# A change to a kernel

A Trainium2 kernel in raw Bass. Each change is traced through the code before it is run; then its result is given, and at the end why.

## The inputs

From the reference program:

~~~python
kernel_name = 'mk_prb_d1_jaxref_r4_488456'
_drawn_inputs = setup_inputs
def setup_inputs(seed: int=0):
    np.random.seed(seed)
    _w = jnp.asarray
    def _L0_attn_setup():
        import jax, jax.numpy as jnp
        import numpy as np
        B, L, D = (4, 1024, 256)
        LN_EPS = 1e-05
        SCAN_EPS = 1e-08
        key = jax.random.key(seed)
        ks = jax.random.split(key, 5)
        s = 1.0 / np.sqrt(D)
        return {'X': jax.random.normal(ks[0], (B, L, D), dtype=jnp.float32), 'Wa': jax.random.normal(ks[1], (D, D), dtype=jnp.float32) * s, 'ba': jnp.zeros((D,), dtype=jnp.float32), 'Wb': jax.random.normal(ks[2], (D, D), dtype=jnp.float32) * s, 'bb': jnp.zeros((D,), dtype=jnp.float32), 'Wc': jax.random.normal(ks[3], (D, D), dtype=jnp.float32) * s, 'bc': jnp.zeros((D,), dtype=jnp.float32), 'gamma': jnp.ones((D,), dtype=jnp.float32), 'beta': jnp.zeros((D,), dtype=jnp.float32), 'h0': jax.random.normal(ks[4], (1, D), dtype=jnp.float32)}
    _L0_attn_in = _L0_attn_setup()
    def _L0_ffn_setup():
        import jax, jax.numpy as jnp
        import numpy as np
        EMB = 256
        FF = 4 * EMB
        def _ternary(w):
            scale = jnp.maximum(jnp.mean(jnp.abs(w)), 1e-08)
            w_t = jnp.clip(jnp.round(w / scale), -1.0, 1.0)
            return w + jax.lax.stop_gradient(w_t - w)
        key = jax.random.key(seed)
        kx, k1, k2, kb1, kb2 = jax.random.split(key, 5)
        x = jax.random.normal(kx, (4, 512, EMB), dtype=jnp.float32)
        lim1 = 1.0 / np.sqrt(EMB)
        lim2 = 1.0 / np.sqrt(FF)
        W1 = jax.random.uniform(k1, (FF, EMB), jnp.float32, -lim1, lim1)
        b1 = jax.random.uniform(kb1, (FF,), jnp.float32, -lim1, lim1)
        W2 = jax.random.uniform(k2, (EMB, FF), jnp.float32, -lim2, lim2)
        b2 = jax.random.uniform(kb2, (EMB,), jnp.float32, -lim2, lim2)
        return {'x': x, 'W1': W1, 'b1': b1, 'W2': W2, 'b2': b2}
    _L0_ffn_in = _L0_ffn_setup()
    _d = {'L0_attn_X': _L0_attn_in['X'], 'L0_attn_Wa': _L0_attn_in['Wa'], 'L0_attn_ba': _L0_attn_in['ba'], 'L0_attn_Wb': _L0_attn_in['Wb'], 'L0_attn_bb': _L0_attn_in['bb'], 'L0_attn_Wc': _L0_attn_in['Wc'], 'L0_attn_bc': _L0_attn_in['bc'], 'L0_attn_gamma': _L0_attn_in['gamma'], 'L0_attn_beta': _L0_attn_in['beta'], 'L0_attn_h0': _L0_attn_in['h0'], 'L0_ffn_W1': _L0_ffn_in['W1'], 'L0_ffn_b1': _L0_ffn_in['b1'], 'L0_ffn_W2': _L0_ffn_in['W2'], 'L0_ffn_b2': _L0_ffn_in['b2']}
    _x0 = _d['L0_attn_X']
    _d['L0_attn_X'] = jax.random.normal(jax.random.fold_in(jax.random.key(seed), 1), (4, 1024, 256), dtype=_x0.dtype)
    del _x0
    return _d
def setup_inputs(seed=0):
    import zlib
    import numpy as np
    out = dict(_drawn_inputs(seed))
    spreads = {'L0_attn_ba': (0.0, 0.8),
     'L0_attn_bb': (0.0, 2.0),
     'L0_attn_bc': (0.0, 2.0),
     'L0_attn_gamma': (1.0, 0.6),
     'L0_attn_beta': (0.0, 0.8)}
    factors = {'L0_attn_Wa': 8.0,
     'L0_attn_Wb': 8.0,
     'L0_attn_Wc': 8.0,
     'L0_attn_h0': 39.373,
     'L0_ffn_b1': 24.272,
     'L0_ffn_b2': 64.0}
    for name, (base, spread) in spreads.items():
        noise = np.random.default_rng([zlib.crc32(name.encode()), seed]).standard_normal(out[name].shape)
        drawn = base * np.exp(spread * noise) if base else spread * noise
        out[name] = jnp.asarray(drawn.astype(out[name].dtype))
    for name, factor in factors.items():
        out[name] = (out[name] * factor).astype(out[name].dtype)
    return out
~~~

## The kernel

This version passes the check below. Parts that the changes do not touch are left out, as marked.

~~~python
from contextlib import ExitStack
import concourse.bass as bass
from concourse import mybir
P = 128
ALU = mybir.AluOpType
ACT = mybir.ActivationFunctionType
AXIS = mybir.AxisListType
F32 = mybir.dt.float32
F16 = mybir.dt.float16
LN_EPS = 1e-5
SCAN_EPS = 1e-8
TERNARY_EPS = 1e-8
ROW_SCALE = 2.0**10
WEIGHT_SCALE = 2.0**6
PROJ_SCALE = ROW_SCALE * WEIGHT_SCALE
LOG_FLOOR = 2.0**-63
ROUNDER = 1.5 * 2.0**23
G_BUFFERS = 4
PIECES = 4
def build(nc, X, Wa, ba, Wb, bb, Wc, bc, gamma, beta, h0, W1, b1, W2, b2, out):
    TILES, L, D = X.shape
    FF = W1.shape[0]
    SUBS = L // P
    KB = D // P
    FB = FF // P
    HALF = L // 2
    HSUBS = SUBS // 2
    NPROJ = 3 * KB
    BN = 6
    PAIRS = SUBS // 2
    assert L == 1024 and KB == 2 and FB == 8 and D == 2 * P and FF == L and TILES >= 3
    PROJ_BIAS, STATE0, B2, B1 = 0, NPROJ, NPROJ + KB, NPROJ + 2 * KB
    NPAR = B1 + FB
    x_rows = X.rearrange("b (s p) d -> p b s d", p=P)
    out_rows = out.rearrange("b (s p) d -> p b s d", p=P)
    with ExitStack() as ctx:
        def sb(name, shape, dt=F32):
            return ctx.enter_context(nc.sbuf_tensor(name, shape, dt))
        def sem(name):
            return ctx.enter_context(nc.semaphore(name))
        slot = [ctx.enter_context(nc.psum_tensor(f"slot{i}", [P, L], F32)) for i in range(4)]
# ... lines 42 to 48 left out
        x_hi = sb("x_hi", [P, SUBS, KB, P], F16)
# ... lines 50 to 52 left out
        gate = [sb(f"gate{i}", [P, KB, L]) for i in range(2)]
        keep = sb("keep", [P, KB, L])
        state = sb("state", [P, KB, L])
# ... lines 56 to 70 left out
        averager = sb("averager", [P, P])
        log_floor = sb("log_floor", [P, 1])
        gamma_rows = sb("gamma_rows", [KB, P])
        beta_rows = sb("beta_rows", [P, D])
        beta_terms = sb("beta_terms", [P, NPROJ, D], F16)
        beta_sums = sb("beta_sums", [P, NPROJ])
        par_rows = sb("par_rows", [NPAR, P])
        par = sb("par", [P, NPAR])
        bias_proj = sb("bias_proj", [P, NPROJ])
        bias_scaled = sb("bias_scaled", [P, NPROJ])
        gamma_scaled = sb("gamma_scaled", [P, KB])
        state0_scaled = sb("state0_scaled", [P, KB])
        abs_sums = sb("abs_sums", [P, 2])
        scales = sb("scales", [P, 2])
        per_scale = sb("per_scale", [P, 2])
# ... lines 86 to 89 left out
        w2T = sb("w2T", [P, FB, D], F16)
        def flat(t, a, b):
            return t[:, a:b, :].rearrange("p a b -> p (a b)")
        w_proj = flat(gelu, 0, 2)[:, 0:NPROJ * D].rearrange("p (j d) -> p j d", d=D)
        w1_rows = flat(g_hi, 0, 4).bitcast(F32)
        w1_tern = flat(g_lo, 0, 2)
        magnitudes = flat(g_lo, 4, 6)
        w2_rows = flat(gate[1], 0, 2)
        w2_tern = flat(g_lo, 6, 8)
        piece_loaded = [sem(f"piece_loaded{i}") for i in range(PIECES)]
        x_loaded = [sem(f"x_loaded{i}") for i in range(TILES)]
        gamma_loaded = sem("gamma_loaded")
        beta_loaded = sem("beta_loaded")
        par_loaded = sem("par_loaded")
        proj_loaded = [sem(f"proj_loaded{i}") for i in range(3)]
        w1_loaded = sem("w1_loaded")
        w2_loaded = sem("w2_loaded")
        out_stored = sem("out_stored")
        pool_consts = sem("pool_consts")
# ... lines 109 to 112 left out
        par_turned = sem("par_turned")
        par_ready = sem("par_ready")
        proj_turned = sem("proj_turned")
        proj_hi = sem("proj_hi")
        proj_lo = sem("proj_lo")
        beta_summed = sem("beta_summed")
        bias_summed = sem("bias_summed")
        bias_ready = sem("bias_ready")
        abs_summed = sem("abs_summed")
        mean_abs = sem("mean_abs")
        mean_floored = sem("mean_floored")
# ... lines 124 to 142 left out
        x_turned = sem("x_turned")
        x_hi_first = sem("x_hi_first")
        x_lo_first = sem("x_lo_first")
# ... lines 146 to 155 left out
        decay_done = sem("decay_done")
        log_done = sem("log_done")
        keep_done = sem("keep_done")
        in_summed = sem("in_summed")
        read_summed = sem("read_summed")
        term_done = sem("term_done")
        state_done = sem("state_done")
# ... lines 163 to 171 left out
        def tile_rows(t, first, n):
            at = (t * SUBS + first) * D
            return rows[:, at:at + n * D]
        def gate_slot(t, e):
            return slot[e] if t == 0 else slot[2 + e]
        in_slot, read_slot = slot[2], slot[3]
        x_turn_slot = (slot[3], slot[1])
        def pair_sums(i):
            return slot[i // 2][:, i % 2 * HALF:(i % 2 + 1) * HALF]
        @block.sync
        def _(sp):
# ... lines 183 to 208 left out
            def turn_x_hi(t):
                turn_x_part(t, x_hi_rows, x_hi, x_hi_made, x_hi_turned)
            def turn_x_lo(t):
                turn_x_part(t, x_lo_rows, x_lo, x_lo_made, x_lo_turned)
# ... lines 213 to 231 left out
            for t in range(TILES):
                for i in range(PAIRS):
                    store(t, i)
                if t + 2 < TILES:
                    turn_z(t + 2)
                    turn_x_hi(t + 2)
                    turn_x_lo(t + 2)
            sp.wait_ge(out_stored, 16 * PAIRS * TILES)
        @block.gpsimd
        def _(pool):
            nc.gpsimd.memset(ident[:], 0.0).then_inc(ident_started, 1)
            pool.wait_ge(ident_started, 1)
            nc.gpsimd.affine_select(out=ident[:], in_=ident[:], compare_op=ALU.not_equal, fill=1.0,
                                    base=0, pattern=[[-1, P]], channel_multiplier=1).then_inc(ident_made, 1)
            nc.gpsimd.memset(minus_half[:], -0.5).then_inc(pool_consts, 1)
            nc.gpsimd.memset(averager[:], 1.0 / (FF * D)).then_inc(pool_consts, 1)
            nc.gpsimd.memset(log_floor[:], LOG_FLOOR).then_inc(pool_consts, 1)
            def norm_rsqrts(t, c, done):
                pool.wait_ge(moments_done, done)
                nc.gpsimd.tensor_tensor(rsqrts[:, t, :, c], with_eps[:, t, :, c], minus_half[:, :, c],
                                        ALU.pow).then_inc(rsqrts_done, 1)
            def second_norm(t):
# ... lines 254 to 260 left out
                for s in range(SUBS):
                    nc.gpsimd.tensor_scalar(zn[:, s, :], tile_rows(t, s, 1), minus_mean[:, t, s:s + 1],
                                            rsqrts[:, t, 1, s:s + 1], ALU.add, ALU.mult).then_inc(zn_done, 1)
            def residuals(t):
                pool.wait_ge(shifts_done, 4 * t + 4)
# ... lines 266 to 314 left out
        def _(act):
            act.dma_start(gamma_rows[:], gamma.rearrange("(k p) -> k p", p=P)).then_inc(gamma_loaded, 16)
            act.dma_start(w_proj[:, 0:KB, :], Wa.rearrange("(k p) d -> p k d", p=P)).then_inc(proj_loaded[0], 16)
            act.dma_start(beta_rows[:], beta.rearrange("(a d) -> a d", a=1).broadcast_to([P, D])
                          ).then_inc(beta_loaded, 16)
            for at, v in ((PROJ_BIAS, ba), (PROJ_BIAS + KB, bb), (PROJ_BIAS + 2 * KB, bc),
                          (STATE0, h0.rearrange("a d -> (a d)")), (B2, b2), (B1, b1)):
                n = v.shape[0] // P
                act.dma_start(par_rows[at:at + n, :], v.rearrange("(k p) -> k p", p=P)).then_inc(par_loaded, 16)
            act.wait_ge(pool_consts, 3)
            nc.scalar.activation(table_probe[:], log_floor[:], ACT.Sigmoid)
            def high_weights(src, j0, j1, n):
                act.wait_ge(proj_turned, n)
                width = (j1 - j0) * P
                for k in range(KB):
                    nc.scalar.activation(w_hi[:, k, j0 * P:j1 * P], src[:, k * width:(k + 1) * width], ACT.Copy,
                                         scale=gamma_scaled[:, k:k + 1]).then_inc(proj_hi, 1)
            def high_first(h, turned, src, dst, done):
                act.wait_ge(turned, h + 1)
                nc.scalar.activation(dst[:, h * HSUBS:(h + 1) * HSUBS].rearrange("p s k q -> p (s k q)"), src[:], ACT.Copy,
                                     scale=ROW_SCALE).then_inc(done, 1)
            def magnitude_sums(m, w, loaded):
                act.wait_ge(loaded, 16)
                if m:
                    act.wait_ge(abs_summed, m)
                nc.scalar.activation(magnitudes, w, ACT.Abs, accum_out=abs_sums[:, m:m + 1]).then_inc(abs_summed, 1)
            act.wait_ge(gamma_ready, 1)
            high_weights(slot[0], 0, KB, 1)
            high_first(0, z_turned, slot[2], z_hi[0], z_hi_first)
# ... lines 344 to 347 left out
            def gates(t):
                for e in range(KB):
                    act.wait_ge(gate_summed, KB * t + e + 1)
                    if t == 1:
                        act.wait_ge(w2_ternary, 2)
                    if t >= 2:
                        act.wait_ge(state_done, KB * (t - 2) + e + 1)
                    nc.scalar.activation(gate[t % 2][:, e, :], gate_slot(t, e)[:], ACT.Sigmoid, bias=bias_proj[:, e:e + 1],
                                         scale=1.0 / PROJ_SCALE).then_inc(gate_done, 1)
            def logs(t):
                for e in range(KB):
                    act.wait_ge(decay_done, KB * t + e + 1)
                    nc.scalar.activation(keep[:, e, :], keep[:, e, :], ACT.Ln, bias=log_floor[:, 0:1],
                                         scale=1.0 / SCAN_EPS).then_inc(log_done, 1)
            def keeps(t):
                for e in range(KB):
                    act.wait_ge(log_done, KB * t + e + 1)
                    nc.scalar.activation(keep[:, e, :], keep[:, e, :], ACT.Sigmoid).then_inc(keep_done, 1)
            def high_z(t):
                act.wait_ge(zn_done, SUBS * t + SUBS)
                if t >= 2:
                    act.wait_ge(z_hi_turned, 16 * (t - 1))
                nc.scalar.activation(z_hi_rows[:], zn[:].rearrange("p s d -> p (s d)"), ACT.Copy,
                                     scale=ROW_SCALE).then_inc(z_hi_made, 1)
            def high_x(t):
                act.wait_ge(xn_done, SUBS * t + SUBS)
                if t >= 2:
                    act.wait_ge(x_hi_turned, 16 * (t - 1))
                    act.wait_ge(x_lo_made, t - 1)
                nc.scalar.activation(x_hi_rows[:], xn[:].rearrange("p s d -> p (s d)"), ACT.Copy,
                                     scale=ROW_SCALE).then_inc(x_hi_made, 1)
            def g_high(t, f):
                act.wait_ge(gelu_done, FB * t + f + 1)
                if t >= 1 and f == 0:
                    act.wait_ge(down_summed, PAIRS * t)
                nc.scalar.copy(g_hi[:, f, :], gelu[:, f % G_BUFFERS, :]).then_inc(g_hi_done, 1)
            def mixed(t, e):
                act.wait_ge(read_done, KB * t + e + 1)
                nc.scalar.activation(state[:, e, :], state[:, e, :], ACT.Identity, bias=par[:, B2 + e:B2 + e + 1],
                                     scale=1.0 / (PROJ_SCALE * PROJ_SCALE)).then_inc(mixed_done, 1)
            act.wait_ge(bias_summed, 1)
            gates(0)
            high_first(0, x_turned, x_turn_slot[0], x_hi, x_hi_first)
            logs(0)
            high_first(1, x_turned, x_turn_slot[1], x_hi, x_hi_first)
            keeps(0)
            act.wait_ge(beta_summed, NPROJ)
            for t in range(TILES):
                for f in range(FB):
                    act.wait_ge(up_summed, FB * t + f + 1)
                    n = FB * t + f - G_BUFFERS + 1
                    if n > 0:
                        act.wait_ge(g_lo_done, n)
                    nc.scalar.activation(gelu[:, f % G_BUFFERS, :], slot[f % 2][:], ACT.Gelu,
                                         bias=par[:, B1 + f:B1 + f + 1], scale=1.0 / ROW_SCALE).then_inc(gelu_done, 1)
                    if f >= 1:
                        g_high(t, f - 1)
                    if t == 0 and f == 2:
                        high_z(1)
                    if t + 1 < TILES and f == (5 if t == 0 else 2):
                        high_x(t + 1)
                    if f == 4:
                        mixed(t, 0)
                g_high(t, FB - 1)
                mixed(t, 1)
                if t + 1 < TILES:
                    gates(t + 1)
                    logs(t + 1)
                    keeps(t + 1)
                if t + 2 < TILES:
                    high_z(t + 2)
        @block.tensor
        def _(pe):
            def half_subs(half):
                return slice(half * HSUBS, (half + 1) * HSUBS)
            def turn_weights(dst, i0, i1):
                n = (i1 - i0) * KB
                for i in range(i0, i1):
                    pe.wait_ge(proj_loaded[i], 16)
                for k in range(KB):
                    for j in range(n):
                        mm = nc.tensor.transpose(dst[:, (k * n + j) * P:(k * n + j + 1) * P],
                                                 w_proj[:, i0 * KB + j, k * P:(k + 1) * P], ident[:])
                mm.then_inc(proj_turned, 1)
            def turn_half(h, src, dst, turned):
                for s in range(HSUBS):
                    for k in range(KB):
                        mm = nc.tensor.transpose(dst[:, (s * KB + k) * P:(s * KB + k + 1) * P],
                                                 src[:, h * HSUBS + s, k * P:(k + 1) * P], ident[:])
                mm.then_inc(turned, 1)
            def average_magnitude(m, dst):
                pe.wait_ge(abs_summed, m + 1)
                nc.tensor.matmul(dst, averager[:], abs_sums[:, m:m + 1], start=True, stop=True).then_inc(mean_abs, 1)
            def project(t, dst, j):
                hi, lo = z_hi[t % 2], z_lo[t % 2]
                passes = [(w, z, k) for w, z in ((w_hi, hi), (w_lo, hi), (w_hi, lo)) for k in range(KB)]
                for n, (w, z, k) in enumerate(passes):
                    for half in range(2):
                        c = slice(half * HALF, (half + 1) * HALF)
                        mm = nc.tensor.matmul(dst[:, c], w[:, k, j * P:(j + 1) * P], z[:, half_subs(half), k, :],
                                              start=(n == 0), stop=(n == len(passes) - 1))
                return mm
            def project_gates_half(h):
                for e in range(KB):
                    c = slice(h * HALF, (h + 1) * HALF)
                    for n, (w, z) in enumerate(((w_hi, z_hi[0]), (w_lo, z_hi[0]), (w_hi, z_lo[0]))):
                        if n == 2:
                            pe.wait_ge(z_lo_first, h + 1)
                        for k in range(KB):
                            mm = nc.tensor.matmul(slot[e][:, c], w[:, k, e * P:(e + 1) * P], z[:, half_subs(h), k, :],
                                                  start=(n == 0 and k == 0), stop=(n == 2 and k == KB - 1))
                    if h == 1:
                        mm.then_inc(gate_summed, 1)
            def keep_warm(n):
                still = averager[:].bitcast(F16)
                for _ in range(n):
                    nc.tensor.matmul(slot[3][:, 0:D], still[:, 0:P], still, start=True, stop=True)
            pe.wait_ge(ident_made, 1)
            pe.wait_ge(gamma_loaded, 16)
            nc.tensor.transpose(slot[0][:, HALF:HALF + KB], gamma_rows[:], ident[0:KB, 0:KB]).then_inc(gamma_turned, 1)
            pe.wait_ge(pool_consts, 2)
            keep_warm(16)
            turn_weights(slot[0], 0, 1)
            keep_warm(8)
            pe.wait_ge(par_loaded, 16 * 6)
            nc.tensor.transpose(slot[1][:, 0:NPAR], par_rows[:], ident[0:NPAR, 0:NPAR]).then_inc(par_turned, 1)
            pe.wait_ge(rsqrts_done, 1)
            keep_warm(12)
            for h in range(2):
                pe.wait_ge(zn_done, HSUBS * (h + 1))
                turn_half(h, zn, slot[2 + h], z_turned)
            pe.wait_ge(proj_lo, KB)
            pe.wait_ge(par_ready, 1)
            pe.wait_ge(z_hi_first, 1)
            project_gates_half(0)
            turn_weights(slot[2], 1, 3)
            pe.wait_ge(z_hi_first, 2)
            pe.wait_ge(z_lo_first, 2)
            average_magnitude(0, slot[3][:, 0:1])
            project_gates_half(1)
            pe.wait_ge(xn_done, HSUBS)
            pe.wait_ge(mean_floored, 1)
            turn_half(0, xn, x_turn_slot[0], x_turned)
            pe.wait_ge(proj_lo, 2 * KB)
            project(0, in_slot, KB).then_inc(in_summed, 1)
            pe.wait_ge(gate_done, 1)
            average_magnitude(1, slot[0][:, HALF:HALF + 1])
            pe.wait_ge(x_lo_first, 1)
            project(0, read_slot, 2 * KB).then_inc(read_summed, 1)
            pe.wait_ge(gate_done, 2)
            pe.wait_ge(xn_done, SUBS)
            turn_half(1, xn, x_turn_slot[1], x_turned)
            def up(t, f):
                if f < 2:
                    if t == 0:
                        pe.wait_ge(w1_turned, 32)
                        pe.wait_ge(x_lo_first, 2)
                        if f == 0:
                            pe.wait_ge(decay_done, KB)
                            pe.wait_ge(mean_floored, 2)
                    else:
                        pe.wait_ge(x_hi_turned, 16 * t)
                        pe.wait_ge(x_lo_turned, 16 * t)
                        pe.wait_ge(out_done, PAIRS * (t - 1) + 2 * (f + 1))
                else:
                    pe.wait_ge(gelu_done, FB * t + f - 1)
                dst = slot[f % 2]
                for k in range(KB):
                    for n, xs in enumerate((x_hi, x_lo)):
                        for half in range(2):
                            c = slice(half * HALF, (half + 1) * HALF)
                            mm = nc.tensor.matmul(dst[:, c], w1T[:, f, k, :], xs[:, half_subs(half), k, :],
                                                  start=(k == 0 and n == 0), stop=(k == KB - 1 and n == 1))
                mm.then_inc(up_summed, 1)
            def turn_mixed(s):
                for e in range(KB):
# ... lines 524 to 527 left out
            def down(s, f, g):
                return nc.tensor.matmul(pair_sums(s // 2)[:, s % 2 * D:(s % 2 + 1) * D], g[:, f, s * P:(s + 1) * P],
                                        w2T[:, f, :], start=(g is g_hi and f == 0 and s % 2 == 0), stop=False,
                                        skip_group_check=True)
            def project_in(t, e):
                if e == 0:
                    pe.wait_ge(decay_done, KB * t + KB)
                else:
                    pe.wait_ge(state_done, KB * t + 1)
                project(t, in_slot, KB + e).then_inc(in_summed, 1)
            def project_read(t, e):
                if e == 0:
                    pe.wait_ge(gate_done, KB * t + 2)
                else:
                    pe.wait_ge(read_done, KB * t + 1)
                project(t, read_slot, 2 * KB + e).then_inc(read_summed, 1)
            def project_gates(t):
                pe.wait_ge(z_hi_turned, 16 * t)
                pe.wait_ge(z_lo_turned, 16 * t)
                for e in range(KB):
                    pe.wait_ge((state_done, read_done)[e], KB * t)
                    project(t, gate_slot(t, e), e).then_inc(gate_summed, 1)
            for t in range(TILES):
                for f in range(FB):
# ... lines 552 to 556 left out
                    elif f == (3 if t == 0 else 5):
                        project_in(t, 1)
                        project_read(t, 1)
                if t < TILES - 1:
                    project_gates(t + 1)
                if t == 0:
                    pe.wait_ge(w2_turned, 16 * KB)
# ... lines 564 to 566 left out
                        pe.wait_ge(g_hi_done, FB * t + f + 1)
                        for s in range(h * HSUBS, (h + 1) * HSUBS):
                            down(s, f, g_hi)
                pe.wait_ge(g_lo_done, FB * t + FB)
                for s in range(SUBS):
                    for f in range(FB):
                        down(s, f, g_lo)
# ... lines 574 to 576 left out
                    if s % 2 == 1:
                        mm.then_inc(down_summed, 1)
        @block.vector
        def _(dve):
            ALL = slice(0, SUBS)
            def statistics(t, s0=0, s1=SUBS):
                for s in range(s0, s1):
                    if t == 0:
                        if s % (SUBS // PIECES) == 0:
                            dve.wait_ge(piece_loaded[s // (SUBS // PIECES)], 16)
                    elif s == 0:
                        dve.wait_ge(x_loaded[t], 16)
                    nc.vector.bn_stats(bn[:, s, :], tile_rows(t, s, 1)).then_inc(bn_done, 1)
            def moments(t, g, done, c=ALL):
                dve.wait_ge(bn_done, done)
                nc.vector.tensor_tensor(mean_gap[:, c], bn[:, c, 1], bn[:, c, 4], ALU.subtract).then_inc(halves_done, 1)
                nc.vector.tensor_tensor(mean_sum[:, c], bn[:, c, 1], bn[:, c, 4], ALU.add).then_inc(halves_done, 1)
                nc.vector.tensor_tensor(square_sum[:, c], bn[:, c, 2], bn[:, c, 5], ALU.add).then_inc(halves_done, 1)
                dve.wait_ge(halves_done, 4 * g + 1)
                nc.vector.scalar_tensor_tensor(gap_square[:, c], mean_gap[:, c], 0.25, mean_gap[:, c],
                                               ALU.mult, ALU.mult).then_inc(halves_done, 1)
                dve.wait_ge(halves_done, 4 * g + 2)
                nc.vector.tensor_scalar(minus_mean[:, t, c], mean_sum[:, c], -0.5, None,
                                        ALU.mult).then_inc(moments_done, 1)
                dve.wait_ge(halves_done, 4 * g + 4)
                nc.vector.scalar_tensor_tensor(var[:, t, c], square_sum[:, c], 1.0 / D, gap_square[:, c],
                                               ALU.mult, ALU.add).then_inc(moments_done, 1)
                dve.wait_ge(moments_done, 4 * g + 2)
                nc.vector.tensor_scalar(with_eps[:, t, 0, c], var[:, t, c], LN_EPS, None,
                                        ALU.add).then_inc(moments_done, 1)
                dve.wait_ge(moments_done, 4 * g + 3)
                nc.vector.scalar_tensor_tensor(with_eps[:, t, 1, c], with_eps[:, t, 0, c], LN_EPS, var[:, t, c],
                                               ALU.mult, ALU.add).then_inc(moments_done, 1)
            def norm(dst, which, t, s, done):
                nc.vector.tensor_scalar(dst[:, s, :], tile_rows(t, s, 1), minus_mean[:, t, s:s + 1],
                                        rsqrts[:, t, which, s:s + 1], ALU.add, ALU.mult).then_inc(done, 1)
            def shifts(t):
                dve.wait_ge(rsqrts_done, t + 2)
                nc.vector.tensor_scalar(growth[:, t, :], rsqrts[:, t, 0, :], 1.0, None, ALU.add).then_inc(shifts_done, 1)
                nc.vector.tensor_tensor(shift[:, t, :], minus_mean[:, t, :], rsqrts[:, t, 0, :],
                                        ALU.mult).then_inc(shifts_done, 1)
                dve.wait_ge(shifts_done, 4 * t + 1)
                nc.vector.reciprocal(per_growth[:, t, :], growth[:, t, :]).then_inc(shifts_done, 1)
                dve.wait_ge(shifts_done, 4 * t + 3)
                nc.vector.tensor_tensor(shift[:, t, :], shift[:, t, :], per_growth[:, t, :],
                                        ALU.mult).then_inc(shifts_done, 1)
            def first_norm(t):
                dve.wait_ge(rsqrts_done, t + 2)
                if t == 1:
                    dve.wait_ge(x_turned, 2)
                else:
                    dve.wait_ge(x_hi_made, t - 1)
                    dve.wait_ge(x_lo_made, t - 1)
                for s in range(SUBS):
                    norm(xn, 0, t, s, xn_done)
            def low_weights(src, j0, j1, n):
                width = (j1 - j0) * P
                for k in range(KB):
                    dve.wait_ge(proj_hi, n + (KB if width < HALF else k + 1))
                    nc.vector.scalar_tensor_tensor(w_lo[:, k, j0 * P:j1 * P], src[:, k * width:(k + 1) * width],
                                                   gamma_scaled[:, k:k + 1], w_hi[:, k, j0 * P:j1 * P],
                                                   ALU.mult, ALU.subtract).then_inc(proj_lo, 1)
            def low_first(h, hi, lo, src, hi_done, done):
                dve.wait_ge(hi_done, h + 1)
                c = slice(h * HSUBS, (h + 1) * HSUBS)
                nc.vector.scalar_tensor_tensor(lo[:, c].rearrange("p s k q -> p (s k q)"), src[:], ROW_SCALE,
                                               hi[:, c].rearrange("p s k q -> p (s k q)"),
                                               ALU.mult, ALU.subtract).then_inc(done, 1)
            def low_rows(lo, hi, of, made, made_count, turned, turned_count, done):
                dve.wait_ge(made, made_count)
                if turned_count > 0:
                    dve.wait_ge(turned, turned_count)
                nc.vector.scalar_tensor_tensor(lo[:], of[:].rearrange("p s d -> p (s d)"), ROW_SCALE, hi[:],
                                               ALU.mult, ALU.subtract).then_inc(done, 1)
            def low_z(t):
                low_rows(z_lo_rows, z_hi_rows, zn, z_hi_made, t, z_lo_turned, 16 * (t - 1), z_lo_made)
            def low_x(t):
                dve.wait_ge(xn_done, SUBS * t + SUBS)
                low_rows(x_lo_rows, x_hi_rows, xn, x_hi_made, t, x_lo_turned, 16 * (t - 1), x_lo_made)
            def beta_dots(j0, j1):
                for j in range(j0, j1):
                    if j % KB == 0:
                        dve.wait_ge(proj_loaded[j // KB], 16)
                    nc.vector.scalar_tensor_tensor(beta_terms[:, j, :], w_proj[:, j, :], 1.0, beta_rows[:],
                                                   ALU.mult, ALU.mult,
                                                   accum_out=beta_sums[:, j:j + 1]).then_inc(beta_summed, 1)
            def biases(n, j0, j1):
                dve.wait_ge(beta_summed, j1)
                dve.wait_ge(par_ready, 1)
                nc.vector.tensor_tensor(bias_proj[:, j0:j1], beta_sums[:, j0:j1], par[:, PROJ_BIAS + j0:PROJ_BIAS + j1],
                                        ALU.add).then_inc(bias_summed, 1)
                if n == 1:
                    dve.wait_ge(bias_summed, 2)
                    nc.vector.tensor_scalar(bias_scaled[:, j0:j1], bias_proj[:, j0:j1], PROJ_SCALE, None,
                                            ALU.mult).then_inc(bias_ready, 1)
            def scale(m, mean):
                dve.wait_ge(mean_abs, m + 1)
                nc.vector.tensor_scalar(scales[:, m:m + 1], mean, TERNARY_EPS, None, ALU.max).then_inc(mean_floored, 1)
                dve.wait_ge(mean_floored, m + 1)
                nc.vector.reciprocal(per_scale[:, m:m + 1], scales[:, m:m + 1]).then_inc(scale_ready, 1)
            def place_zero(t):
                dve.wait_ge(gate_done, KB * t + 1)
                nc.vector.memset(gate_slot(t, 0)[:, 0:1], 0.0).then_inc(zero_placed, 1)
                dve.wait_ge(zero_placed, t + 1)
            def decay(t, e):
                dve.wait_ge(gate_done, KB * t + e + 1)
                if t >= 1:
                    dve.wait_ge(term_done, KB * (t - 1) + e + 1)
                nc.vector.tensor_tensor_scan(keep[:, e, :], gate[t % 2][:, e, :],
                                             gate_slot(t, 0)[:, 0:1].broadcast_to([P, L]), 1.0,
                                             ALU.mult, ALU.add).then_inc(decay_done, 1)
            def term(t, e):
                n = KB * t + e + 1
                dve.wait_ge(in_summed, n)
                dve.wait_ge(keep_done, n)
                nc.vector.scalar_tensor_tensor(in_slot[:], in_slot[:], bias_scaled[:, KB + e:KB + e + 1],
                                               keep[:, e, :], ALU.add, ALU.mult).then_inc(term_done, 1)
            def advance(t, e):
                n = KB * t + e + 1
                dve.wait_ge(term_done, n)
                if t >= 1:
                    dve.wait_ge(down_summed, PAIRS * t)
                nc.vector.tensor_tensor_scan(state[:, e, :], gate[t % 2][:, e, :], in_slot[:],
                                             state0_scaled[:, e:e + 1], ALU.mult, ALU.add).then_inc(state_done, 1)
            def read(t, e):
                n = KB * t + e + 1
                dve.wait_ge(state_done, n)
                dve.wait_ge(read_summed, n)
                nc.vector.scalar_tensor_tensor(state[:, e, :], read_slot[:],
                                               bias_scaled[:, 2 * KB + e:2 * KB + e + 1], state[:, e, :],
                                               ALU.add, ALU.mult).then_inc(read_done, 1)
            def finish(t, i):
                dve.wait_ge(down_summed, PAIRS * t + i + 1)
                dve.wait_ge(residual_done, SUBS * t + 2 * i + 2)
                r = tile_rows(t, 2 * i, 2)
                nc.vector.tensor_tensor(r, pair_sums(i), r, ALU.add).then_inc(out_done, 1)
            dve.wait_ge(gamma_turned, 1)
            nc.vector.tensor_scalar(gamma_scaled[:], slot[0][:, HALF:HALF + KB], WEIGHT_SCALE, None,
                                    ALU.mult).then_inc(gamma_ready, 1)
            for h in range(2):
                statistics(0, h * HSUBS, (h + 1) * HSUBS)
# ... lines 718 to 721 left out
                    norm(zn, 1, 0, s, zn_done)
                if h == 0:
                    low_weights(slot[0], 0, KB, 0)
            dve.wait_ge(par_turned, 1)
            nc.vector.tensor_copy(par[:], slot[1][:, 0:NPAR]).then_inc(par_ready, 1)
            low_first(0, z_hi[0], z_lo[0], slot[2], z_hi_first, z_lo_first)
            dve.wait_ge(beta_loaded, 16)
            beta_dots(0, KB)
            low_first(1, z_hi[0], z_lo[0], slot[3], z_hi_first, z_lo_first)
            biases(0, 0, KB)
            scale(0, slot[3][:, 0:1])
            low_weights(slot[2], KB, NPROJ, KB)
            place_zero(0)
            decay(0, 0)
            low_first(0, x_hi, x_lo, x_turn_slot[0], x_hi_first, x_lo_first)
            scale(1, slot[0][:, HALF:HALF + 1])
            decay(0, 1)
            low_first(1, x_hi, x_lo, x_turn_slot[1], x_hi_first, x_lo_first)
            statistics(1)
            moments(1, 2, 2 * SUBS)
            beta_dots(KB, NPROJ)
            biases(1, KB, NPROJ)
            nc.vector.tensor_scalar(state0_scaled[:], par[:, STATE0:STATE0 + KB], PROJ_SCALE, None,
                                    ALU.mult).then_inc(bias_ready, 1)
            shifts(0)
            dve.wait_ge(bias_ready, 2)
            for t in range(TILES):
                if t >= 1:
# ... lines 750 to 753 left out
                    read(0, 0)
                if t + 1 < TILES:
                    first_norm(t + 1)
                    shifts(t + 1)
                    low_z(t + 1)
                if t >= 1:
                    term(t, 0)
                    advance(t, 0)
                    read(t, 0)
                    if t + 1 < TILES:
                        low_x(t + 1)
                term(t, 1)
                advance(t, 1)
                read(t, 1)
                if t == 0:
                    low_x(1)
                if t + 2 < TILES:
                    statistics(t + 2)
                    moments(t + 2, t + 3, SUBS * (t + 3))
                if t + 1 < TILES:
# ... lines 774 to 779 left out
_INS = ["L0_attn_X", "L0_attn_Wa", "L0_attn_ba", "L0_attn_Wb", "L0_attn_bb", "L0_attn_Wc", "L0_attn_bc",
        "L0_attn_gamma", "L0_attn_beta", "L0_attn_h0", "L0_ffn_W1", "L0_ffn_b1", "L0_ffn_W2", "L0_ffn_b2"]
def kernel(**inputs):
# ... lines 783 to 788 left out
    for name in _INS:
        a = _np.ascontiguousarray(inputs[name])
        arrays[f"in_{name}_dram"] = a
        args.append(nc.dram_tensor(f"in_{name}_dram", a.shape, _mybir.dt.from_np(a.dtype), kind="ExternalInput").ap())
    shape = inputs["L0_attn_X"].shape
    args.append(nc.dram_tensor("out_dram", shape, _mybir.dt.float32, kind="ExternalOutput").ap())
# ... lines 795 to 798 left out
~~~

## The check

Each version is built for the chip and then run in the instruction-level simulator with its race detector on. The run must end, and the outputs must be finite and agree with the reference within bounds. A version can fail by a data race, a semaphore race, a deadlock, NaN or inf, wrong values, a read of memory that it has not written, or a refusal by the build. The simulator fills memory that was never written with NaN and refuses most reads of bytes that still belong to an earlier tile. The race detector takes semaphore waits and drains, with what follows from them, as order. Queue order serves between TensorE's matmuls and transposes, except in the row-tile case below; on another engine it does not order a compute instruction's write after an earlier compute instruction's read, whatever the distance. It also counts as data races, when nothing orders them, two engines on one PSUM bank and 32-partition quadrant, reads included; two matmuls from different row tiles of one tiling mode into one bank and quadrant; and two Pool instructions in which different Q7 cores both read or both write the same 16 partitions, the cores being counted from each operand's start partition. A wait on an engine's compute instruction covers its earlier compute instructions. Most reads of SBUF or PSUM bytes last written under another tensor's name are refused, padding included.

## Change 1, to the kernel above

~~~diff
--- before.py
+++ after.py
@@ -29,7 +29,7 @@
     BN = 6
     PAIRS = SUBS // 2
     assert L == 1024 and KB == 2 and FB == 8 and D == 2 * P and FF == L and TILES >= 3
-    PROJ_BIAS, STATE0, B2, B1 = 0, NPROJ, NPROJ + KB, NPROJ + 2 * KB
+    PROJ_BIAS, STATE0, B2, BETA, B1 = 0, NPROJ, NPROJ + KB, NPROJ + 2 * KB, NPROJ + 3 * KB
     NPAR = B1 + FB
     x_rows = X.rearrange("b (s p) d -> p b s d", p=P)
     out_rows = out.rearrange("b (s p) d -> p b s d", p=P)
@@ -71,15 +71,13 @@
         averager = sb("averager", [P, P])
         log_floor = sb("log_floor", [P, 1])
         gamma_rows = sb("gamma_rows", [KB, P])
-        beta_rows = sb("beta_rows", [P, D])
-        beta_terms = sb("beta_terms", [P, NPROJ, D], F16)
-        beta_sums = sb("beta_sums", [P, NPROJ])
         par_rows = sb("par_rows", [NPAR, P])
         par = sb("par", [P, NPAR])
-        bias_proj = sb("bias_proj", [P, NPROJ])
+        par_scaled = sb("par_scaled", [P, NPROJ + KB])
+        bias_gate = sb("bias_gate", [P, KB])
         bias_scaled = sb("bias_scaled", [P, NPROJ])
         gamma_scaled = sb("gamma_scaled", [P, KB])
-        state0_scaled = sb("state0_scaled", [P, KB])
+        ones = sb("ones", [P, 1])
         abs_sums = sb("abs_sums", [P, 2])
         scales = sb("scales", [P, 2])
         per_scale = sb("per_scale", [P, 2])
@@ -96,10 +94,10 @@
         magnitudes = flat(g_lo, 4, 6)
         w2_rows = flat(gate[1], 0, 2)
         w2_tern = flat(g_lo, 6, 8)
+        w_beta = flat(state, 0, 2)[:, 0:NPROJ * D].rearrange("p (k n) -> p k n", k=KB)
         piece_loaded = [sem(f"piece_loaded{i}") for i in range(PIECES)]
         x_loaded = [sem(f"x_loaded{i}") for i in range(TILES)]
         gamma_loaded = sem("gamma_loaded")
-        beta_loaded = sem("beta_loaded")
         par_loaded = sem("par_loaded")
         proj_loaded = [sem(f"proj_loaded{i}") for i in range(3)]
         w1_loaded = sem("w1_loaded")
@@ -115,8 +113,9 @@
         proj_turned = sem("proj_turned")
         proj_hi = sem("proj_hi")
         proj_lo = sem("proj_lo")
+        par_scaled_made = sem("par_scaled_made")
+        beta_weighted = sem("beta_weighted")
         beta_summed = sem("beta_summed")
-        bias_summed = sem("bias_summed")
         bias_ready = sem("bias_ready")
         abs_summed = sem("abs_summed")
         mean_abs = sem("mean_abs")
@@ -246,6 +245,7 @@
             nc.gpsimd.memset(minus_half[:], -0.5).then_inc(pool_consts, 1)
             nc.gpsimd.memset(averager[:], 1.0 / (FF * D)).then_inc(pool_consts, 1)
             nc.gpsimd.memset(log_floor[:], LOG_FLOOR).then_inc(pool_consts, 1)
+            nc.gpsimd.memset(ones[:], 1.0).then_inc(pool_consts, 1)
             def norm_rsqrts(t, c, done):
                 pool.wait_ge(moments_done, done)
                 nc.gpsimd.tensor_tensor(rsqrts[:, t, :, c], with_eps[:, t, :, c], minus_half[:, :, c],
@@ -315,10 +315,8 @@
         def _(act):
             act.dma_start(gamma_rows[:], gamma.rearrange("(k p) -> k p", p=P)).then_inc(gamma_loaded, 16)
             act.dma_start(w_proj[:, 0:KB, :], Wa.rearrange("(k p) d -> p k d", p=P)).then_inc(proj_loaded[0], 16)
-            act.dma_start(beta_rows[:], beta.rearrange("(a d) -> a d", a=1).broadcast_to([P, D])
-                          ).then_inc(beta_loaded, 16)
             for at, v in ((PROJ_BIAS, ba), (PROJ_BIAS + KB, bb), (PROJ_BIAS + 2 * KB, bc),
-                          (STATE0, h0.rearrange("a d -> (a d)")), (B2, b2), (B1, b1)):
+                          (STATE0, h0.rearrange("a d -> (a d)")), (B2, b2), (BETA, beta), (B1, b1)):
                 n = v.shape[0] // P
                 act.dma_start(par_rows[at:at + n, :], v.rearrange("(k p) -> k p", p=P)).then_inc(par_loaded, 16)
             act.wait_ge(pool_consts, 3)
@@ -352,13 +350,12 @@
                         act.wait_ge(w2_ternary, 2)
                     if t >= 2:
                         act.wait_ge(state_done, KB * (t - 2) + e + 1)
-                    nc.scalar.activation(gate[t % 2][:, e, :], gate_slot(t, e)[:], ACT.Sigmoid, bias=bias_proj[:, e:e + 1],
+                    nc.scalar.activation(gate[t % 2][:, e, :], gate_slot(t, e)[:], ACT.Sigmoid, bias=bias_gate[:, e:e + 1],
                                          scale=1.0 / PROJ_SCALE).then_inc(gate_done, 1)
-            def logs(t):
-                for e in range(KB):
-                    act.wait_ge(decay_done, KB * t + e + 1)
-                    nc.scalar.activation(keep[:, e, :], keep[:, e, :], ACT.Ln, bias=log_floor[:, 0:1],
-                                         scale=1.0 / SCAN_EPS).then_inc(log_done, 1)
+            def log(t, e):
+                act.wait_ge(decay_done, KB * t + e + 1)
+                nc.scalar.activation(keep[:, e, :], keep[:, e, :], ACT.Ln, bias=log_floor[:, 0:1],
+                                     scale=1.0 / SCAN_EPS).then_inc(log_done, 1)
             def keeps(t):
                 for e in range(KB):
                     act.wait_ge(log_done, KB * t + e + 1)
@@ -385,13 +382,12 @@
                 act.wait_ge(read_done, KB * t + e + 1)
                 nc.scalar.activation(state[:, e, :], state[:, e, :], ACT.Identity, bias=par[:, B2 + e:B2 + e + 1],
                                      scale=1.0 / (PROJ_SCALE * PROJ_SCALE)).then_inc(mixed_done, 1)
-            act.wait_ge(bias_summed, 1)
+            act.wait_ge(bias_ready, 1)
             gates(0)
-            high_first(0, x_turned, x_turn_slot[0], x_hi, x_hi_first)
-            logs(0)
-            high_first(1, x_turned, x_turn_slot[1], x_hi, x_hi_first)
+            for h in range(2):
+                high_first(h, x_turned, x_turn_slot[h], x_hi, x_hi_first)
+                log(0, h)
             keeps(0)
-            act.wait_ge(beta_summed, NPROJ)
             for t in range(TILES):
                 for f in range(FB):
                     act.wait_ge(up_summed, FB * t + f + 1)
@@ -402,17 +398,21 @@
                                          bias=par[:, B1 + f:B1 + f + 1], scale=1.0 / ROW_SCALE).then_inc(gelu_done, 1)
                     if f >= 1:
                         g_high(t, f - 1)
-                    if t == 0 and f == 2:
+                    if t == 0 and f == 4:
                         high_z(1)
-                    if t + 1 < TILES and f == (5 if t == 0 else 2):
+                    if 1 <= t < TILES - 1 and f == 2:
                         high_x(t + 1)
-                    if f == 4:
+                    if t >= 1 and f == 4:
                         mixed(t, 0)
                 g_high(t, FB - 1)
+                if t == 0:
+                    high_x(1)
+                    mixed(0, 0)
                 mixed(t, 1)
                 if t + 1 < TILES:
                     gates(t + 1)
-                    logs(t + 1)
+                    for e in range(KB):
+                        log(t + 1, e)
                     keeps(t + 1)
                 if t + 2 < TILES:
                     high_z(t + 2)
@@ -438,6 +438,13 @@
             def average_magnitude(m, dst):
                 pe.wait_ge(abs_summed, m + 1)
                 nc.tensor.matmul(dst, averager[:], abs_sums[:, m:m + 1], start=True, stop=True).then_inc(mean_abs, 1)
+            def sum_beta(dst, j0, j1):
+                pe.wait_ge(beta_weighted, KB if j0 == 0 else 2 * KB)
+                for j in range(j0, j1):
+                    for k in range(KB):
+                        mm = nc.tensor.matmul(dst[:, j - j0:j - j0 + 1], w_beta[:, k, j * P:(j + 1) * P], ones[:],
+                                              start=(k == 0), stop=(k == KB - 1))
+                mm.then_inc(beta_summed, 1)
             def project(t, dst, j):
                 hi, lo = z_hi[t % 2], z_lo[t % 2]
                 passes = [(w, z, k) for w, z in ((w_hi, hi), (w_lo, hi), (w_hi, lo)) for k in range(KB)]
@@ -465,11 +472,11 @@
             pe.wait_ge(ident_made, 1)
             pe.wait_ge(gamma_loaded, 16)
             nc.tensor.transpose(slot[0][:, HALF:HALF + KB], gamma_rows[:], ident[0:KB, 0:KB]).then_inc(gamma_turned, 1)
-            pe.wait_ge(pool_consts, 2)
+            pe.wait_ge(pool_consts, 4)
             keep_warm(16)
             turn_weights(slot[0], 0, 1)
             keep_warm(8)
-            pe.wait_ge(par_loaded, 16 * 6)
+            pe.wait_ge(par_loaded, 16 * 7)
             nc.tensor.transpose(slot[1][:, 0:NPAR], par_rows[:], ident[0:NPAR, 0:NPAR]).then_inc(par_turned, 1)
             pe.wait_ge(rsqrts_done, 1)
             keep_warm(12)
@@ -477,26 +484,31 @@
                 pe.wait_ge(zn_done, HSUBS * (h + 1))
                 turn_half(h, zn, slot[2 + h], z_turned)
             pe.wait_ge(proj_lo, KB)
+            pe.wait_ge(beta_weighted, KB)
             pe.wait_ge(par_ready, 1)
             pe.wait_ge(z_hi_first, 1)
             project_gates_half(0)
             turn_weights(slot[2], 1, 3)
             pe.wait_ge(z_hi_first, 2)
             pe.wait_ge(z_lo_first, 2)
+            sum_beta(slot[3][:, KB:2 * KB], 0, KB)
             average_magnitude(0, slot[3][:, 0:1])
             project_gates_half(1)
             pe.wait_ge(xn_done, HSUBS)
             pe.wait_ge(mean_floored, 1)
+            pe.wait_ge(bias_ready, 1)
             turn_half(0, xn, x_turn_slot[0], x_turned)
             pe.wait_ge(proj_lo, 2 * KB)
+            pe.wait_ge(beta_weighted, 2 * KB)
             project(0, in_slot, KB).then_inc(in_summed, 1)
             pe.wait_ge(gate_done, 1)
+            sum_beta(slot[0][:, HALF + KB:HALF + NPROJ], KB, NPROJ)
             average_magnitude(1, slot[0][:, HALF:HALF + 1])
-            pe.wait_ge(x_lo_first, 1)
-            project(0, read_slot, 2 * KB).then_inc(read_summed, 1)
             pe.wait_ge(gate_done, 2)
             pe.wait_ge(xn_done, SUBS)
             turn_half(1, xn, x_turn_slot[1], x_turned)
+            pe.wait_ge(x_lo_first, 1)
+            project(0, read_slot, 2 * KB).then_inc(read_summed, 1)
             def up(t, f):
                 if f < 2:
                     if t == 0:
@@ -505,6 +517,7 @@
                         if f == 0:
                             pe.wait_ge(decay_done, KB)
                             pe.wait_ge(mean_floored, 2)
+                            pe.wait_ge(bias_ready, 2)
                     else:
                         pe.wait_ge(x_hi_turned, 16 * t)
                         pe.wait_ge(x_lo_turned, 16 * t)
@@ -557,7 +570,7 @@
                     elif f == (3 if t == 0 else 5):
                         project_in(t, 1)
                         project_read(t, 1)
-                if t < TILES - 1:
+                if 1 <= t < TILES - 1:
                     project_gates(t + 1)
                 if t == 0:
                     pe.wait_ge(w2_turned, 16 * KB)
@@ -567,6 +580,8 @@
                         pe.wait_ge(g_hi_done, FB * t + f + 1)
                         for s in range(h * HSUBS, (h + 1) * HSUBS):
                             down(s, f, g_hi)
+                if t == 0:
+                    project_gates(1)
                 pe.wait_ge(g_lo_done, FB * t + FB)
                 for s in range(SUBS):
                     for f in range(FB):
@@ -653,22 +668,19 @@
             def low_x(t):
                 dve.wait_ge(xn_done, SUBS * t + SUBS)
                 low_rows(x_lo_rows, x_hi_rows, xn, x_hi_made, t, x_lo_turned, 16 * (t - 1), x_lo_made)
-            def beta_dots(j0, j1):
-                for j in range(j0, j1):
-                    if j % KB == 0:
-                        dve.wait_ge(proj_loaded[j // KB], 16)
-                    nc.vector.scalar_tensor_tensor(beta_terms[:, j, :], w_proj[:, j, :], 1.0, beta_rows[:],
-                                                   ALU.mult, ALU.mult,
-                                                   accum_out=beta_sums[:, j:j + 1]).then_inc(beta_summed, 1)
-            def biases(n, j0, j1):
-                dve.wait_ge(beta_summed, j1)
-                dve.wait_ge(par_ready, 1)
-                nc.vector.tensor_tensor(bias_proj[:, j0:j1], beta_sums[:, j0:j1], par[:, PROJ_BIAS + j0:PROJ_BIAS + j1],
-                                        ALU.add).then_inc(bias_summed, 1)
-                if n == 1:
-                    dve.wait_ge(bias_summed, 2)
-                    nc.vector.tensor_scalar(bias_scaled[:, j0:j1], bias_proj[:, j0:j1], PROJ_SCALE, None,
-                                            ALU.mult).then_inc(bias_ready, 1)
+            def weigh_beta(src, j0, j1):
+                width = (j1 - j0) * P
+                for k in range(KB):
+                    nc.vector.tensor_scalar(w_beta[:, k, j0 * P:j1 * P], src[:, k * width:(k + 1) * width],
+                                            par[:, BETA + k:BETA + k + 1], None, ALU.mult).then_inc(beta_weighted, 1)
+            def bias_of_gate(sums):
+                dve.wait_ge(beta_summed, 1)
+                nc.vector.tensor_tensor(bias_gate[:], sums, par[:, PROJ_BIAS:PROJ_BIAS + KB],
+                                        ALU.add).then_inc(bias_ready, 1)
+            def biases_scaled(sums):
+                dve.wait_ge(beta_summed, 2)
+                nc.vector.scalar_tensor_tensor(bias_scaled[:, KB:NPROJ], sums, PROJ_SCALE, par_scaled[:, KB:NPROJ],
+                                               ALU.mult, ALU.add).then_inc(bias_ready, 1)
             def scale(m, mean):
                 dve.wait_ge(mean_abs, m + 1)
                 nc.vector.tensor_scalar(scales[:, m:m + 1], mean, TERNARY_EPS, None, ALU.max).then_inc(mean_floored, 1)
@@ -697,7 +709,7 @@
                 if t >= 1:
                     dve.wait_ge(down_summed, PAIRS * t)
                 nc.vector.tensor_tensor_scan(state[:, e, :], gate[t % 2][:, e, :], in_slot[:],
-                                             state0_scaled[:, e:e + 1], ALU.mult, ALU.add).then_inc(state_done, 1)
+                                             par_scaled[:, STATE0 + e:STATE0 + e + 1], ALU.mult, ALU.add).then_inc(state_done, 1)
             def read(t, e):
                 n = KB * t + e + 1
                 dve.wait_ge(state_done, n)
@@ -722,28 +734,28 @@
                     norm(zn, 1, 0, s, zn_done)
                 if h == 0:
                     low_weights(slot[0], 0, KB, 0)
-            dve.wait_ge(par_turned, 1)
-            nc.vector.tensor_copy(par[:], slot[1][:, 0:NPAR]).then_inc(par_ready, 1)
+                    dve.wait_ge(par_turned, 1)
+                    nc.vector.tensor_copy(par[:], slot[1][:, 0:NPAR]).then_inc(par_ready, 1)
+            dve.wait_ge(par_ready, 1)
+            weigh_beta(slot[0], 0, KB)
             low_first(0, z_hi[0], z_lo[0], slot[2], z_hi_first, z_lo_first)
-            dve.wait_ge(beta_loaded, 16)
-            beta_dots(0, KB)
+            nc.vector.tensor_scalar(par_scaled[:], par[:, PROJ_BIAS:STATE0 + KB], PROJ_SCALE, None,
+                                    ALU.mult).then_inc(par_scaled_made, 1)
             low_first(1, z_hi[0], z_lo[0], slot[3], z_hi_first, z_lo_first)
-            biases(0, 0, KB)
             scale(0, slot[3][:, 0:1])
+            bias_of_gate(slot[3][:, KB:2 * KB])
             low_weights(slot[2], KB, NPROJ, KB)
+            weigh_beta(slot[2], KB, NPROJ)
             place_zero(0)
             decay(0, 0)
             low_first(0, x_hi, x_lo, x_turn_slot[0], x_hi_first, x_lo_first)
             scale(1, slot[0][:, HALF:HALF + 1])
             decay(0, 1)
+            dve.wait_ge(par_scaled_made, 1)
+            biases_scaled(slot[0][:, HALF + KB:HALF + NPROJ])
             low_first(1, x_hi, x_lo, x_turn_slot[1], x_hi_first, x_lo_first)
             statistics(1)
             moments(1, 2, 2 * SUBS)
-            beta_dots(KB, NPROJ)
-            biases(1, KB, NPROJ)
-            nc.vector.tensor_scalar(state0_scaled[:], par[:, STATE0:STATE0 + KB], PROJ_SCALE, None,
-                                    ALU.mult).then_inc(bias_ready, 1)
-            shifts(0)
             dve.wait_ge(bias_ready, 2)
             for t in range(TILES):
                 if t >= 1:
@@ -754,9 +766,10 @@
                     read(0, 0)
                 if t + 1 < TILES:
                     first_norm(t + 1)
-                    shifts(t + 1)
-                    low_z(t + 1)
                 if t >= 1:
+                    if t + 1 < TILES:
+                        shifts(t + 1)
+                        low_z(t + 1)
                     term(t, 0)
                     advance(t, 0)
                     read(t, 0)
@@ -766,7 +779,10 @@
                 advance(t, 1)
                 read(t, 1)
                 if t == 0:
+                    low_z(1)
                     low_x(1)
+                    shifts(0)
+                    shifts(1)
                 if t + 2 < TILES:
                     statistics(t + 2)
                     moments(t + 2, t + 3, SUBS * (t + 3))
~~~

### Trace

1. The diff, hunk by hunk.
- Parameters: `BETA` = 10, `B1` moves 10→12, `NPAR` 18→20.
- SBUF: beta_rows, beta_terms, beta_sums, bias_proj and state0_scaled go. `par_scaled` [128,8], `bias_gate` [128,2] and `ones` [128,1] come.
- `w_beta` is a view of `state`, 1536 columns as [128,2,768].
- Semaphores: `par_scaled_made` and `beta_weighted` are new, beta_loaded and bias_summed go.
- Pool: a fourth `pool_consts` increment.
- ACT: beta joins the `par_rows` loads; gates take `bias_gate`; `log(t, e)` is interleaved with `high_first`; the wait on `beta_summed` goes; high_z(1), high_x(1) and mixed(0,0) move later.
- PE: `sum_beta` into slot[3] columns 2:4 and slot[0] columns 514:518; more waits; turn_half(1) precedes the read projection; project_gates(1) moves after the g_hi downs.
- DVE: `weigh_beta`, `bias_of_gate` and `biases_scaled` replace the dots; the `par` copy moves up; low_z(1), shifts(0) and shifts(1) move behind read(0, 1).

2. Parameter rows. The loop makes 7 loads of 16 each, and PE waits `par_loaded, 16 * 7` = 112. Rows are 0:6, 6:8, 8:10, 10:12 and 12:20, so all 20 are written before the transpose. `par_scaled` takes `par[:, 0:8]`, with h0 at 6:8, which is what `advance` reads at `STATE0 + e`.

3. `pool_consts` totals 4: minus_half, averager, log_floor, ones. ACT needs 3, reached at log_floor; PE needs 4, which covers averager and `ones`. All increments come from one in-order queue, so each threshold names one instruction.

4. Are the new sums the old dots? turn_weights leaves W transposed: the partition is input d of block k, and the column is feature j. `weigh_beta` multiplies by `par[:, BETA + k]` = beta[128k+p]. Slot[0] has width 256 and slot[2] width 512, and targets `j0 * P:j1 * P` are 0:256 and 256:768. The matmul w_beta.T @ ones gives, per feature partition, the sum over both k. That equals the removed dot. `biases_scaled` forms sums*PROJ_SCALE + PROJ_SCALE*bias, the old value. All operands are fp32, the matmul pair has K=128, M=128, N=1, and each DVE instruction has at most one PSUM tensor.

5. PSUM accumulation bits. For column j, k=0 starts and k=1 adds before the next column starts. The Trainium skill's PSUM page says `first_mm` clears bits over the whole bank but leaves data, so finished columns survive, and so do they through `average_magnitude`'s start. No other group is open in slot[3] bank 0 or slot[0] bank 1 at those points.

6. Slot[0] bank 0 is read by weigh_beta(0). ACT's high_weights reads it too, yet low_weights waited `proj_hi` 2 first. PE overwrites it in project_gates_half(0) only after `beta_weighted, KB`. Slot[2] works alike: bank k is read after proj_hi 3 and 4, and project(0, in_slot) waits `beta_weighted, 2 * KB`.

7. Slot[3] columns 2:4. PE writes after z_hi_first 2 and z_lo_first 2, so both readers of the turned z are done. DVE's scale(0) waits mean_abs 1, after the last PE write there; `bias_of_gate` follows. Could turn_half(0, xn) overwrite during that read? PE waits `bias_ready, 1` first, which excludes it.

8. Slot[0] columns 514:518. `gate_done, 1` ends ACT's read. At the same time DVE may run place_zero and decay(0,0), touching slot[0] column 0, bank 0; the sums are in bank 1 (columns 512 up). Different banks do not collide. DVE reads bank 1 after mean_abs 2 and beta_summed 2; up(0,0) waits decay_done 2, mean_floored 2 and bias_ready 2 before writing.

9. `w_beta` in `state`. First writes are weigh_beta's; sum_beta(0) reads 0:256 of each k after beta_weighted 2, and DVE writes 256:768, disjoint, only after `bias_of_gate` has waited for beta_summed 1. Can advance(0,0) overwrite while PE reads? DVE itself passed `beta_summed, 2` in `biases_scaled`, before the tile loop. The view carries the name `state`, so later reads see no foreign name.

10. Removed waits. `beta_summed, NPROJ` kept gelu from overwriting w_proj during DVE dots. Only PE transposes read w_proj now, and `act.wait_ge(up_summed, 1)` follows them on PE. `bias_summed` becomes `bias_ready, 1`, which also orders `par` for ACT, since DVE waited par_ready earlier. `beta_rows` has no reader left.

11. Startup order, as a possible cycle. DVE waits par_turned inside h=0; PE turns par after ident, gamma, pool_consts 4, Wa and par loads, none needing h=1. PE then needs rsqrts_done 1 and zn_done. Later, PE at bias_ready 1 needs scale(0) and bias_of_gate, which need mean_abs 1 and beta_summed 1, both issued. ACT gates(0) gives gate_done 1 and 2. PE does sum_beta, average (abs_summed 2), turn_half(1), then waits x_lo_first 1. ACT does high_first(0), log(0,0) after decay_done 1, high_first(1) after x_turned 2, log(0,1). DVE does decay(0,0), low_first(0), scale(1), decay(0,1), biases_scaled, low_first(1). Each wait points backwards.

12. New x order: turn_half(1) fills slot[1] after gate_done 2; par was read there before par_ready. project(0, read_slot) overwrites slot[3] after x_lo_first 1, whose DVE producer waited x_hi_first 1. Both readers are finished.

13. Tile 0 order. ACT's high_z(1) at f=4 needs zn_done 16 and g_lo_done 1. DVE after read(0,1) does low_z(1), then low_x(1) needing x_hi_made 1; high_x(1) follows g_high(0,7), needing g_lo_done 4 for gelu 7. PE's f=3 projections supply in_summed 2 and read_summed 2 without needing any of these. project_gates(1) then needs z_hi_turned and z_lo_turned 16, state_done 2 and read_done 2. It follows g_hi_done 8. ACT reaches gates(1) after both mixed calls, needing only read_done 2 before. No printed cycle arises.

14. project_gates(1) between the g_hi and g_lo downs writes slot[2] and slot[3]; pair sums live in slot[0] and slot[1], so their bits remain set.

15. Moved shifts. Calls still run 0,1,2,3, so counts 4t+1 to 4t+4 hold; their inputs are per-t columns that persist. Pool's residuals(0) waits shifts_done 4, now after low_x(1). Were residuals(0) queued on Pool before the first four low_gelu calls of tile 0, or before second_norm(1), the chain ACT → DVE → Pool would close. The Pool order is in left-out lines, so this is unresolved. If residuals come after those calls, finish(0) gets them in time, because DVE issues the shifts before it.

16. Later tiles. At t=1 high_x(2) is at f=2, mixed(1,0) at f=4, and shifts(2) and low_z(2) follow first_norm(2), as before. At t=3 the high_x and project_gates conditions are false. SP's turns of tile 1 get their made counts later but still unconditionally; their guards on x_hi reuse are unseen and unchanged.

17. Weighing. No printed line gives a race, wrong value or refused operand. The riskiest new access is `w_beta` inside `state`, closed by `dve.wait_ge(beta_summed, 2)` ahead of the first advance. What remains is the unseen Pool order against the later shifts, a possible hang. The forecast is a pass.

Verdict before the run: it passes the check (chance of passing: 86 in 100).

### Result

The version passed the check. It also gave the right result on a Trainium2 chip.

## Why change 1 passed

A near version failed with a data race:

~~~text
PsumBankConflict: PSUM bank conflict (core 0): DVE READ(slot3) and the earlier PE WRITE(slot3) both use PSUM bank 6, partitions 0-31, and nothing orders them: the earlier instruction is PE instruction #83 and engine DVE is only synchronized with PE instructions through #79.
Prior Instruction I-726 :  PE Matmult out=[dt.float32@slot3_set+3:[[1024, 128], [1, 1]]] in=[dt.float32@ones_set:[[1, 128], [1, 1]], dt.float32@state_set+896:[[2048, 128], [1, 128]]] start_tensor_calc=False stop_tensor_calc=True tile_size=(128, 128) tile_position=(0, 0)  update:S[beta_summed]++1
[cut]
~~~

From that version to this one:

~~~diff
--- before.py
+++ after.py
@@ -492,6 +492,6 @@
             pe.wait_ge(z_hi_first, 2)
             pe.wait_ge(z_lo_first, 2)
+            sum_beta(slot[3][:, KB:2 * KB], 0, KB)
             average_magnitude(0, slot[3][:, 0:1])
-            sum_beta(slot[3][:, KB:2 * KB], 0, KB)
             project_gates_half(1)
             pe.wait_ge(xn_done, HSUBS)
@@ -503,9 +503,9 @@
             project(0, in_slot, KB).then_inc(in_summed, 1)
             pe.wait_ge(gate_done, 1)
+            sum_beta(slot[0][:, HALF + KB:HALF + NPROJ], KB, NPROJ)
             average_magnitude(1, slot[0][:, HALF:HALF + 1])
             pe.wait_ge(gate_done, 2)
             pe.wait_ge(xn_done, SUBS)
             turn_half(1, xn, x_turn_slot[1], x_turned)
-            sum_beta(slot[0][:, HALF + KB:HALF + NPROJ], KB, NPROJ)
             pe.wait_ge(x_lo_first, 1)
             project(0, read_slot, 2 * KB).then_inc(read_summed, 1)
~~~

The fragile place is slot[3] bank 6. PE writes beta sums to columns 2:4 and the mean to column 0 there, and DVE's `scale(0, slot[3][:, 0:1])` waits only for `mean_abs` 1. In this version `sum_beta(slot[3][:, KB:2 * KB], 0, KB)` is queued before `average_magnitude(0, slot[3][:, 0:1])`. The mean's increment therefore covers the sums, and DVE reads only after PE's last write to that bank. `bias_ready` 1 then holds back PE's next overwrite.

The near version queued the mean first. Its message shows DVE synchronized through PE #79, likely the averaging matmul. The conflicting write is #83, the last of the four sum matmuls: column 3, `state_set+896`, with the `beta_summed` increment. The reader is likely the first instruction of `scale(0)`, since `bias_of_gate` waits for `beta_summed` 1. The columns are disjoint, but both lie in one bank and quadrant.

The rule is in the check and the message. The Trainium skill's PSUM page says such an overlap raises a collision on the chip. Slot[0] bank 1 follows the same pattern: its sum now precedes `average_magnitude(1, ...)`. The near version's late sum there likely had the same hazard; not run to a report.

The trace in hindsight. The forecast was right. Step 7 decided it: "DVE's scale(0) waits mean_abs 1, after the last PE write there". Step 8 closes the slot[0] counterpart. Step 17 ranks `w_beta` in `state` as the riskiest access; the near version broke on the PSUM bank instead.

Step 13 is false in "needing only read_done 2 before": before gates(1), ACT also passes `xn_done` 16 in high_x(1), and `g_lo_done` 4 for gelu 7.

Steps 13, 15 and 16 leaned on left-out lines: part of the PE loops, the Pool order and SP's guards. The pass settles step 15's doubt: no deadlock arises from the later shifts.

To carry over. When a matmul is added to a PSUM bank that another engine already reads behind a different matmul's semaphore, check that the new write is queued before the matmul that signals, or that another wait orders it and the read, because disjoint columns of one bank and quadrant still conflict when nothing orders them.
